# A change to a kernel

A Trainium2 kernel in raw Bass. Each change is traced through the code before it is run; then its result is given, and at the end why.

## The inputs

From the reference program:

~~~python
kernel_name = 'mk_gnn_resnorm_d4_gnn_r8_68a773'
~~~

The reference program's inputs, by name, type and shape:

~~~text
x: float32 [6250, 128]
src: int32 [106250]
dst: int32 [106250]
edge_type_8: int32 [106250]
edge_weight: float32 [106250]
L0_gnn_coef1: float32 [8, 4]
L0_gnn_bases1: float32 [4, 128, 128]
L0_gnn_loopw1: float32 [128, 128]
L0_gnn_bias1: float32 [128]
L0_gnn_coef2: float32 [8, 4]
L0_gnn_bases2: float32 [4, 128, 128]
L0_gnn_loopw2: float32 [128, 128]
L0_gnn_bias2: float32 [128]
L0_gnn_coef3: float32 [8, 4]
L0_gnn_bases3: float32 [4, 128, 128]
L0_gnn_loopw3: float32 [128, 128]
L0_gnn_bias3: float32 [128]
L1_gnn_W: float32 [128, 256]
L1_gnn_b: float32 [128]
L2_gnn_w1: float32 [8, 128, 128]
L2_gnn_sl1: float32 [128, 128]
L2_gnn_b1: float32 [128]
L2_gnn_w2: float32 [8, 128, 128]
L2_gnn_sl2: float32 [128, 128]
L2_gnn_b2: float32 [128]
L3_gnn_W: float32 [128, 256]
L3_gnn_b: float32 [128]
~~~

## The kernel

This version passes the check below. Parts that the changes do not touch are left out, as marked.

~~~python
import concourse.bass as bass
from concourse import mybir
from contextlib import ExitStack
F32 = mybir.dt.float32
BF16 = mybir.dt.bfloat16
I32 = mybir.dt.int32
ALU = mybir.AluOpType
ACT = mybir.ActivationFunctionType
# ... lines 9 to 14 stand in the diff
N_RELS = 8
N_BASES = 4
WIN = 16
KEYS = WIN * N_RELS
HALF = 8
RING = 2 * HALF
BLOCKS = 8
BLOCK = 104
# ... lines 23 to 28 stand in the diff
CHUNKS = -(-N_NODES // CHUNK)
NP = CHUNKS * CHUNK
LAST = N_NODES - (CHUNKS - 1) * CHUNK
LAG = 4
SHORT_LAG = 2
PARTS = 3
MAX_PASSES = -(-N_NODES // WIN)
# ... lines 36 to 38 left out
BUCKETS = NP // BUCKET
PADS = N_EDGES // D
ROW = D + 2
GROUP = 4
GROUPS = TILES // GROUP
DEEP = 8
ROUNDS = GROUPS // DEEP
SPAN = 2 * BUCKET
TRASH = TILES * D
MAX_SWEEPS = BUCKETS
BLOCK_EDGES = HALF * D
BLOCKS_OF = NP // D
# ... lines 51 to 53 left out
REL, MEAN = "relational", "mean"
LAYERS = [
    dict(kind=REL, src="x", lin=0, add=("x",), norm=False),
    dict(kind=REL, src="h", lin=1, add=("h",), norm=False),
    dict(kind=REL, src="h", lin=2, add=("h", "x"), norm=True),
    dict(kind=MEAN, mean=0, weighted=True, norm=True),
    dict(kind=REL, src="x", lin=3, add=(), norm=False),
    dict(kind=REL, src="h", lin=4, add=("x",), norm=True),
    dict(kind=MEAN, mean=1, weighted=False, norm=True),
]
REL_BEFORE = [sum(x["kind"] == REL for x in LAYERS[:n]) for n in range(len(LAYERS) + 1)]
MEAN_BEFORE = [sum(x["kind"] == MEAN for x in LAYERS[:n]) for n in range(len(LAYERS) + 1)]
NORM_BEFORE = [sum(x["norm"] for x in LAYERS[:n]) for n in range(len(LAYERS) + 1)]
NORMS = sum(x["norm"] for x in LAYERS)
KEPT_BEFORE = [sum(not x["norm"] for x in LAYERS[:n]) for n in range(len(LAYERS) + 1)]
# ... lines 69 to 74 left out
def edge_passes(eng, P, more, before, turn, opened=None, moved=None):
# ... lines 76 to 83 left out
def edge_chunks(nc, eng, P, more, before, turn, round_end, step, last, lag):
    def rounds(c):
        start = eng.value_load(round_end[0:1, bass.ds(c, 1)], min_val=0, max_val=TURNS)
        end = eng.value_load(round_end[0:1, bass.ds(c + 1, 1)], min_val=0, max_val=TURNS)
        with eng.If(start < end):
            with eng.Fori(0, end - start) as n:
                i = nc.s_assert_within(start + n, min_val=0, max_val=TURNS - 1,
                                       skip_runtime_bounds_check_because="rounds before end, which is TURNS at most")
# ... lines 92 to 101 left out
def sum_sweeps(eng, left, turn, opened=None, moved=None):
# ... lines 103 to 133 left out
def build(nc, x, x_cols, src, src_cols, dst, etype, weight_cols, coefs, bases, loops, rel_ws, mean_ws, biases, mean_biases, out):
    with ExitStack() as ctx:
        def sb(name, shape, dt=F32):
            return ctx.enter_context(nc.sbuf_tensor(name, shape, dt))
        def bank(name):
            return ctx.enter_context(nc.psum_tensor(name, [128, 512], F32))
        def sem(name):
            return ctx.enter_context(nc.semaphore(name))
# ... lines 142 to 148 left out
        nodes = {"x": xT, "h": hT}
# ... lines 150 to 175 left out
        ident = sb("ident", [128, 128])
# ... lines 177 to 180 left out
        unused_i = sb("unused_i", [128, 4], I32)
# ... lines 182 to 189 left out
        mean_bias = sb("mean_bias", [PARTS, 2 * D])
        bias_part = sb("bias_part", [PARTS, 2 * D], BF16)
        bias_part_f = sb("bias_part_f", [PARTS, PARTS, 2 * D])
        bias_parts = sb("bias_parts", [PARTS, 2 * D], BF16)
# ... lines 194 to 203 stand in the diff
        sums = work[:, :].rearrange("p (h r t v) -> p h r t v", h=2, r=N_RELS, v=WIN)
        hots = [onehot[:, 0:GROUP * GROUP, :].rearrange("p (g k) n -> p g k n", k=GROUP),
                work[:, :].rearrange("p (g k n) -> p g k n", g=GROUP, n=D)]
        block_hot = work[:, 0:2 * HALF * 2 * BLOCKS_OF].rearrange("p (h s w b) -> p h s w b", h=2, s=HALF, w=2)
# ... lines 208 to 210 left out
        bucket_hot = ring[0:BUCKETS, RING * D:RING * D + BLOCK_EDGES]
        ranked = ring[0:BUCKETS, RING * D + BLOCK_EDGES:RING * D + 2 * BLOCK_EDGES]
        run = sb("run", [D, BLOCK_EDGES])
        before = run[:, 0:HALF * BUCKETS].rearrange("p (s b) -> p s b", b=BUCKETS)
        starts_of = sb("starts_of", [D, RING])
        total = sb("total", [D, BUCKETS])
        below = sb("below", [D, BUCKETS])
# ... lines 218 to 251 left out
        SUM = [bank("sum0"), bank("sum1")]
        MSG = [bank("msg0"), bank("msg1")]
        LIN = [bank("lin0"), bank("lin1")]
        IOTA = bank("iota_ps")
        AGG = bank("agg")
# ... lines 257 to 259 left out
        COUNTED = LIN[0]
# ... lines 261 to 263 left out
        dve_step = sem("dve_step")
        src_cast, key_set, low_set = sem("src_cast"), sem("key_set"), sem("low_set")
        turned_in = sem("turned_in")
        tables_set = sem("tables_set")
# ... lines 268 to 273 stand in the diff
        evacuated = [sem(f"evacuated{q}") for q in range(4)]
        messaged = [sem(f"messaged{h}") for h in range(2)]
        added = sem("added")
        pass_moved = sem("pass_moved")
# ... lines 278 to 284 left out
        totals_set, totals_in = sem("totals_set"), sem("totals_in")
# ... lines 286 to 290 left out
        lanes_set = sem("lanes_set")
# ... lines 292 to 296 left out
        flats_step, settle_step = sem("flats_step"), sem("settle_step")
        scaled = [sem(f"scaled{q}") for q in range(4)]
        tagged = [sem(f"tagged{q}") for q in range(4)]
# ... lines 300 to 307 stand in the diff
        grouped = sem("grouped")
        group_added = sem("group_added")
        sweep_moved = sem("sweep_moved")
# ... lines 311 to 317 left out
        y_ready, y_kept = sem("y_ready"), sem("y_kept")
# ... lines 319 to 321 left out
        x_in = [sem(f"x_in{n}") for n in range(4)]
        rows_dma = [sem(f"rows_dma{j}") for j in range(2)]
        back_turned, x_kept = sem("back_turned"), sem("x_kept")
# ... lines 325 to 327 left out
            return l * len(range(j, CHUNKS, 2))
        OPENED = 16
        GATHER_PASS = 16 * TURNS
# ... lines 331 to 338 stand in the diff
            eng.wait_ge(rows_ready, c + (l * CHUNKS + 5))
            if l < len(LAYERS) - 1:
                eng.dma_start(tables[l % 2][cols(c), :].rearrange("(k p) d -> p k d", p=D),
                              rows[:, j, :, :]).then_inc(rows_dma[j], 16)
            elif type(c) is int and c == CHUNKS - 1:
                eng.dma_start(out[c * CHUNK:N_NODES, :], rows[0:LAST, j, 0, :]).then_inc(rows_dma[j], 16)
# ... lines 345 to 348 left out
        def _(sp):
# ... lines 350 to 353 left out
            for n, (c, c_end) in enumerate(X_LOADS):
                sp.dma_start(xT[:, c * CHUNK:c_end * CHUNK], x_cols[:, c * CHUNK:c_end * CHUNK]).then_inc(x_in[n], 16)
            sp.wait_ge(passes_set, 1)
            P = sp.value_load(passes[0:1, 0:1], min_val=1, max_val=MAX_PASSES)
            more = sp.value_load(passes[0:1, 1:2], min_val=0, max_val=MAX_PASSES - 1)
            def lend(l, n, p, between=None):
# ... lines 360 to 363 left out
                for part_of in range(QUAD):
# ... lines 365 to 371 left out
                    for first in range(D // QUAD * part_of, D // QUAD * (part_of + 1), 8):
                        _, sources = nc.values_load_multi_w_load_instructions(
                            lent_i[0:1, first:first + 8], engines=[SP], min_val=0, max_val=N_NODES - 1,
                            skip_runtime_bounds_check_because="sources are numbers of nodes")
# ... lines 376 to 380 left out
                sp.wait_ge(summed[3], free)
# ... lines 382 to 418 left out
            with sp.Fori(0, P) as p:
# ... lines 420 to 426 left out
                with sp.Fori(0, TURNS) as i:
                    k = sp.snap(count(P, p, 0, i))
                    for h in range(2):
                        _, starts = nc.values_load_multi_w_load_instructions(
                            window[0:1, bass.ds(i * RING + HALF * h, HALF)], engines=[SP], min_val=0,
                            max_val=NP - WIN,
                            skip_runtime_bounds_check_because="starts are destinations, held to NP - WIN on the chip")
                        for s in range(HALF):
# ... lines 435 to 437 left out
                            sp.dma_start(win_rows[:, HALF * h + s, :],
                                         tables[(l - 1) % 2][bass.ds(starts[s], WIN), :]).then_inc(win_in[q], 16)
                        with sp.If(i < TURNS - 1):
                            sp.wait_ge(near_ready[h], k + 2)
                            at = nc.s_assert_within(i + 1, min_val=1, max_val=TURNS - 1,
                                                    skip_runtime_bounds_check_because="the condition above")
# ... lines 444 to 446 left out
            sp.wait_ge(groups_set, 1)
            sweeps = sp.value_load(sweeps_i[0:1, 0:1], min_val=1, max_val=MAX_SWEEPS)
            with sp.Fori(0, sweeps) as p:
                n = sp.snap(p * GROUPS)
                for i in range(ROUNDS):
                    for g in range(DEEP):
                        G = DEEP * i + g
# ... lines 454 to 460 left out
            for j in range(2):
                sp.wait_ge(rows_dma[j], 16 * dma_before(len(LAYERS), j) + 16)
        @block.gpsimd
        def _(pool):
            nc.gpsimd.memset(ident[:, :], 0.0).then_inc(consts_set, 1)
# ... lines 466 to 476 left out
            nc.gpsimd.affine_select(out=ident[:, :], in_=ident[:, :], compare_op=ALU.not_equal, fill=1.0, base=0,
# ... lines 478 to 482 left out
            nc.gpsimd.iota(lane[:, :], [[0, 1]], base=0, channel_multiplier=1,
                           allow_small_or_imprecise_dtypes=True).then_inc(lanes_set, 1)
            nc.gpsimd.iota(unused_i[:, :], [[D, 4]], base=2 * TILES * D, channel_multiplier=1).then_inc(lanes_set, 1)
            nc.gpsimd.iota(first_aside[:, :], [[D, RING]], base=TRASH, channel_multiplier=1,
                           allow_small_or_imprecise_dtypes=True).then_inc(lanes_set, 1)
            nc.gpsimd.iota(edge_of[:, :], [[GROUP * D, GROUPS]], base=0, channel_multiplier=0,
# ... lines 489 to 494 stand in the diff
            more = pool.value_load(passes[0:1, 1:2], min_val=0, max_val=MAX_PASSES - 1)
            for l, layer in enumerate(LAYERS):
                r, m = REL_BEFORE[l], MEAN_BEFORE[l]
                if layer["kind"] == MEAN:
                    if m == 0:
                        for q in range(4):
                            nc.gpsimd.indirect_dma_start(
                                out=sorted_rows, out_offset=bass.IndirectOffsetOnAxis(ap=unused_i[:, q:q + 1], axis=0),
                                in_=iota[:, 0:ROW], in_offset=None).then_inc(scattered[q], 16)
                        with pool.Fori(0, P) as p:
                            k = pool.snap(count(P, p, 0, 0))
# ... lines 506 to 518 left out
                            pool.sem_inc(all_scattered, 1)
                        pool.wait_ge(groups_set, 1)
                        sweeps = pool.value_load(sweeps_i[0:1, 0:1], min_val=1, max_val=MAX_SWEEPS)
                        with pool.Fori(0, sweeps) as p:
                            n = pool.snap(p * ROUNDS)
                            for i in range(ROUNDS):
                                for g in range(DEEP):
                                    G = DEEP * i + g
# ... lines 527 to 536 left out
                    with pool.Fori(0, sweeps) as p:
                        n = pool.snap(sweeps * GROUPS + p * GROUPS)
                        for i in range(ROUNDS):
                            for g in range(DEEP):
                                G = DEEP * i + g
                                pool.wait_ge(grouped, n + (G + 1))
                                apart(pool)
                                for t in range(GROUP):
                                    at = GROUP * G + t
                                    nc.gpsimd.indirect_dma_start(
                                        out=gather_in[:, g, t, :], out_offset=None, in_=tables[(l - 1) % 2][:, :],
                                        in_offset=bass.IndirectOffsetOnAxis(ap=dst2_i[:, at:at + 1], axis=0),
                                    ).then_inc(gathered[g], 16)
                    continue
# ... lines 551 to 554 left out
                with pool.Fori(0, P) as p:
                    pool.sem_inc(pass_opened, 1)
                    k = pool.snap(count(P, p, r, 0))
                    for i in range(TURNS):
                        for h in range(2):
                            pool.wait_ge(summed[2 * h + 1], k + (i + 1))
                            apart(pool)
# ... lines 562 to 576 stand in the diff
            act.sem_inc(evacuated[2], 1)
            act.sem_inc(evacuated[3], 1)
            act.sem_inc(own_kept, 2)
            act.sem_inc(pos_kept, 1)
            act.sem_inc(acc_set, 2)
            act.sem_inc(x_kept, 2)
            for j in range(2):
                act.sem_inc(rows_dma[j], 16)
# ... lines 585 to 591 left out
            act.activation(srcT[:, :], srcT_i, ACT.Copy).then_inc(src_cast, 1)
            for n, (tile, banks) in enumerate(((keyT, SUM), (offT, MSG))):
                for b in range(2):
                    act.wait_ge(turned_in, 2 * n + b + 2)
                    act.activation(tile[:, b * 4 * BLOCK:(b + 1) * 4 * BLOCK], banks[b][:, 0:4 * BLOCK],
                                   ACT.Copy).then_inc(tables_set, 1)
            act.wait_ge(turned_in, 6)
            act.activation(coef[:, :, :, :].rearrange("p n r b -> p (n r b)"), AGG[:, 0:3 * N_RELS * N_BASES],
                           ACT.Copy).then_inc(tables_set, 1)
            act.wait_ge(weights_in, 16 * 4)
            act.dma_start(rel_w[:, :, :, :], rel_ws).then_inc(late_weights_in, 16)
# ... lines 603 to 608 stand in the diff
            def start_acc(layer, c, j):
                act.wait_ge(acc_lin, c + (REL_BEFORE[LAYERS.index(layer)] * CHUNKS + 1))
                at = cols(c) if layer is LAYERS[0] else held(c)
                act.activation(acc[:, at], LIN[j % 2][:, 0:at.size], ACT.Identity,
# ... lines 613 to 615 left out
            P = act.value_load(passes[0:1, 0:1], min_val=1, max_val=MAX_PASSES)
            more = act.value_load(passes[0:1, 1:2], min_val=0, max_val=MAX_PASSES - 1)
            for l, layer in enumerate(LAYERS):
                rel = layer["kind"] == REL
# ... lines 620 to 629 stand in the diff
                    def evacuate(i, k):
                        for h in range(2):
                            act.wait_ge(messaged[h], k + 1)
                            for q in (2 * h, 2 * h + 1):
                                act.wait_ge(summed[q], k + 1 + q % 2)
                                act.activation(
# ... lines 636 to 641 stand in the diff
                        act.wait_ge(own_turned, n + (c + 1))
                        act.activation(hT[:, cols(c)], SUM[c % 2][:, :], ACT.Copy).then_inc(own_kept, 1)
                    def tags(k, i):
                        for q in range(4):
                            four = bass.ds(i * RING + 4 * q, 4)
                            act.wait_ge(scattered[q], k * 64 + OPENED)
                            act.activation(scat[:, 4 * q:4 * q + 4, D], srcT[:, four], ACT.Copy)
                            act.activation(scat[:, 4 * q:4 * q + 4, D + 1], dstT[:, four], ACT.Copy).then_inc(tagged[q], 1)
                            if q % 2:
                                weigh_blocks(q // 2, k, i)
                    def weigh_blocks(h, k, i):
                        act.wait_ge(blocks_set[h], k + 1)
                        for t in range(HALF):
                            e = i * RING + HALF * h + t
                            last = act.activation(block_hot[:, h, t, 1, :], block_hot[:, h, t, 0, :], ACT.Copy,
                                                  scale=wgtT[:, e:e + 1])
                        last.then_inc(hot_ready[h], 1)
                    if m == 0:
                        act.wait_ge(lows_read, 2)
                        with act.Fori(0, P) as p:
                            for c in range(CHUNKS):
                                keep_own(c, p * CHUNKS)
                                for u in range(TURNS // CHUNKS):
                                    i = u + TURNS // CHUNKS * c
                                    tags(act.snap(count(P, p, 0, i)), i)
                    else:
                        for c in range(CHUNKS):
                            keep_own(c, P * CHUNKS)
                def buffer_free(c, j, n):
                    act.wait_ge(rows_dma[j], n * 16 + (16 * dma_before(l, j) + 16))
                if not layer["norm"]:
                    def rows_out(c, j, n, end):
                        if is_chunk(c - 1):
# ... lines 675 to 677 left out
                            act.activation(rows[:, 1 - j, 0:held_by, :].rearrange("p k d -> p (k d)"), LIN[1 - j][:, 0:held_by * D],
                                           ACT.Copy).then_inc(rows_ready, 1)
# ... lines 680 to 683 left out
                    continue
# ... lines 685 to 699 left out
                else:
                    for c in range(CHUNKS + 3):
                        norm_step(c, c % 2, None, None)
        @block.tensor
# ... lines 704 to 710 stand in the diff
                pe.sem_inc(expanded[q], 1)
            for h in range(2):
                pe.sem_inc(counted[h], 1)
            pe.sem_inc(pos_summed, 1)
            pe.sem_inc(grouped, DEEP)
            pe.sem_inc(turned, 2)
            pe.sem_inc(back_turned, 4)
            pe.wait_ge(consts_set, 8)
            def turn_table(tile, banks):
                for b in range(2):
                    for c in range(4):
                        last = nc.tensor.transpose(banks[b][:, c * BLOCK:(c + 1) * BLOCK], tile[:, 4 * b + c, :],
                                                   ident[0:BLOCK, 0:BLOCK])
                    last.then_inc(turned_in, 1)
# ... lines 725 to 738 left out
            def back(layer, c, j):
                n = NORM_BEFORE[LAYERS.index(layer)]
                pe.wait_ge(rows_ready, c + (LAYERS.index(layer) * CHUNKS + 5))
                pe.wait_ge(x_kept, c + (n * CHUNKS + 2))
                for s in range(blocks_of(c)):
                    last = nc.tensor.transpose(AGG[:, s * D:(s + 1) * D], rows[:, j, s, :], ident[:, :])
                last.then_inc(back_turned, 1)
            def own(layer, c, j):
                r = REL_BEFORE[LAYERS.index(layer)]
                pe.wait_ge(acc_set, c + (r * CHUNKS + 1))
                at = cols(c) if layer is LAYERS[0] else held(c)
                nc.tensor.matmul(LIN[j % 2][:, 0:at.size], loop_w[:, layer["lin"], :],
                                 nodes[layer["src"]][:, at], start=True, stop=True).then_inc(acc_lin, 1)
# ... lines 752 to 759 left out
            P = pe.value_load(passes[0:1, 0:1], min_val=1, max_val=MAX_PASSES)
            more = pe.value_load(passes[0:1, 1:2], min_val=0, max_val=MAX_PASSES - 1)
            for l, layer in enumerate(LAYERS):
                rel = layer["kind"] == REL
                r = REL_BEFORE[l]
                if rel:
                    if l == 2:
                        pe.wait_ge(totals_set, 1)
                        pe.wait_ge(pos_kept, 2 * TURNS + 1)
                        nc.tensor.matmul(AGG[:, 0:BUCKETS], ones[0:BUCKETS, :], total[0:BUCKETS, :],
                                         start=True, stop=True).then_inc(totals_in, 1)
                    if l == 0:
                        for n, (first, end) in enumerate(X_LOADS):
                            pe.wait_ge(x_in[n], 16)
                            for c in range(first, end):
                                own(layer, c, c)
                        pe.wait_ge(tables_set, 5)
                    else:
                        pe.wait_ge(rows_ready, 4 + CHUNKS * l)
                        if layer["src"] == "x":
                            pe.wait_ge(x_kept, 2 + CHUNKS * NORM_BEFORE[l])
                        else:
                            pe.wait_ge(y_kept, CHUNKS * KEPT_BEFORE[l])
                        chunk_loop(pe, lambda c, j, n: own(layer, c, j))
                    if layer["lin"] < 3:
                        W = mix_w
                        pe.wait_ge(part, layer["lin"] + 1)
# ... lines 787 to 798 stand in the diff
                    def sum_pos(i):
                        pe.wait_ge(ranked_set, i + (r * TURNS + 1))
                        pe.wait_ge(pos_kept, i + (r * TURNS + 1))
                        for t in range(HALF):
                            last = nc.tensor.matmul(AGG[:, t:t + 1], ranked[:, t * D:(t + 1) * D], ones[0:BUCKETS, 0:1],
                                                    start=True, stop=True)
                        last.then_inc(pos_summed, 1)
                    def messages_ranking(i, k):
# ... lines 807 to 821 stand in the diff
                                    last = nc.tensor.matmul(SUM[q % 2][:, t * KEYS:(t + 1) * KEYS], rows_in[:, 4 * q + t, :],
                                                            onehot[:, 4 * q + t, :], start=True, stop=True)
                                last.then_inc(summed[q], 1)
                            for q in (2 * h, 2 * h + 1):
                                pe.wait_ge(evacuated[q], k + 1 + h)
                            pe.wait_ge(added, k * RING + HALF * h + HALF)
                            for n in range(N_RELS):
                                last = nc.tensor.matmul(MSG[h][:, 0:HALF * WIN], W[:, n, :],
# ... lines 830 to 835 stand in the diff
                    def own_rows(c, n):
                        pe.wait_ge(own_kept, n + (c + 1))
                        apart(pe)
                        rows_of = SUM[c % 2]
# ... lines 840 to 842 left out
                        for s in range(SUB):
                            at = c * CHUNK + s * D
                            last = nc.tensor.matmul(rows_of[:, s * D:(s + 1) * D], xT[:, at:at + D], mean_wT[:, m, 0, :],
                                                    start=False, stop=(s == SUB - 1))
                        last.then_inc(own_turned, 1)
                    def expand(i, k):
                        for h in range(2):
                            for q in (2 * h, 2 * h + 1):
# ... lines 851 to 853 left out
                                for t in range(4):
                                    e = (4 * (q % 2) + t) * D
                                    last = nc.tensor.matmul(MSG[q % 2][:, t * D:(t + 1) * D], nearT[h][:, e:e + D],
                                                            win_rows[:, 4 * q + t, :], start=True, stop=True)
                                last.then_inc(expanded[q], 1)
                        for h in range(2):
                            pe.wait_ge(hot_ready[h], k + 1)
                            for t in range(HALF):
                                last = nc.tensor.matmul(COUNTED[:, 0:2 * BLOCKS_OF], onehot[:, HALF * h + t, :],
                                                        block_hot[:, h, t, :, :].rearrange("p w b -> p (w b)"),
                                                        start=False, stop=False)
                            last.then_inc(counted[h], 1)
                    pe.wait_ge(folded, 3)
                    if m == 0:
# ... lines 868 to 877 left out
                        pe.wait_ge(groups_set, 1)
                        sweeps = pe.value_load(sweeps_i[0:1, 0:1], min_val=1, max_val=MAX_SWEEPS)
                        left = pe.value_load(sweeps_i[0:1, 1:2], min_val=0, max_val=MAX_SWEEPS - 1)
# ... lines 881 to 884 left out
                    def add_up(i, n):
                        x0 = pe.snap(sweeps * (m * GROUPS) + n * DEEP)
                        for g in range(DEEP):
                            b, at = g // GROUP, g % GROUP
                            pe.wait_ge(group_hot, x0 + (g + 1))
                            if at == 0:
                                pe.wait_ge(group_added, x0 + (g + GROUP))
# ... lines 892 to 898 stand in the diff
                                                        start=(t == 0), stop=(t == GROUP - 1))
                            last.then_inc(grouped, 1)
                def mix_sums(c, j):
# ... lines 902 to 904 left out
                    for s in range(blocks_of(c)):
                        at = c * CHUNK + s * D
                        last = nc.tensor.matmul(LIN[j][:, s * D:(s + 1) * D], acc[:, at:at + D], mean_wT[:, m, 1, :],
                                                start=True, stop=True)
                    last.then_inc(turned, 1)
                def turn(c, j):
                    pe.wait_ge(y_ready, c + (r * CHUNKS + 1))
                    pe.wait_ge(rows_ready, c + (l * CHUNKS + 3))
                    for s in range(blocks_of(c)):
                        last = nc.tensor.transpose(LIN[j][:, s * D:(s + 1) * D], y[:, j, s * D:(s + 1) * D], ident[:, :])
                    last.then_inc(turned, 1)
# ... lines 916 to 943 left out
        def _(dve):
# ... lines 945 to 989 left out
            each = [BLOCK, CHUNKS, BLOCKS]
# ... lines 991 to 1004 left out
            P = dve.value_load(passes[0:1, 0:1], min_val=1, max_val=MAX_PASSES)
            more = dve.value_load(passes[0:1, 1:2], min_val=0, max_val=MAX_PASSES - 1)
            for l, layer in enumerate(LAYERS):
                rel = layer["kind"] == REL
                r, m = REL_BEFORE[l], MEAN_BEFORE[l]
                if rel and layer["lin"] < 3:
                    n = layer["lin"]
                    if l == 2:
                        dve.wait_ge(rank_step, 4 * TURNS + 1)
                        nc.vector.tensor_scalar(total[0:BUCKETS, :], ident[0:BUCKETS, 0:BUCKETS],
                                                run[0:BUCKETS, BLOCK_EDGES - 1:BLOCK_EDGES], None, ALU.mult).then_inc(totals_set, 1)
                    dve.wait_ge(tables_set, 5)
                    dve.wait_ge(weights_in, 16 * 4)
                    for b in range(N_BASES):
                        for e in range(N_RELS):
                            by = coef[:, n, e, b:b + 1]
# ... lines 1021 to 1033 left out
                if l == 1:
# ... lines 1035 to 1043 left out
                    link(nc.vector.tensor_scalar(mean_bias[:, :], bias_part_f[:, 0, :], ident[0:PARTS, 0:1], None, ALU.mult))
                    for n in range(1, PARTS):
                        ins = nc.vector.scalar_tensor_tensor(mean_bias[:, :], bias_part_f[:, n, :], ident[0:PARTS, n:n + 1],
# ... lines 1047 to 1049 left out
                if l == 2:
                    dve.wait_ge(totals_in, 1)
                    link(nc.vector.tensor_copy(below[:, :], AGG[:, 0:BUCKETS]))
                    link(nc.vector.scalar_tensor_tensor(before[:, 0, :], IOTA[:, NATURAL:NATURAL + BUCKETS], lane[:, 0:1],
                                                        below[:, :], ALU.is_le, ALU.mult, accum_out=upto[:, 0:1]))
                    for n in range(2):
# ... lines 1056 to 1076 stand in the diff
                    dve.wait_ge(pos_kept, 2 * TURNS + 1)
                def onehots(h, i, k):
                    dve.wait_ge(summed[2 * h + 1], k + 1)
                    each = [D, 4, KEYS]
                    for q in (2 * h, 2 * h + 1):
                        nc.vector.tensor_tensor(onehot[:, 4 * q:4 * q + 4, :], IOTA[:, 0:KEYS].unsqueeze(1).broadcast_to(each),
                                                keyT[:, bass.ds(i * RING + 4 * q, 4)].unsqueeze(2).broadcast_to(each),
                                                ALU.is_equal).then_inc(onehot_ready[q], 1)
                def adds(h, i, k):
                    _, starts = nc.values_load_multi_w_load_instructions(
                        window[0:1, bass.ds(i * RING + HALF * h, HALF)], engines=[DVE], min_val=0, max_val=NP - WIN,
                        skip_runtime_bounds_check_because="starts are destinations, held to NP - WIN on the chip")
                    dve.wait_ge(messaged[h], k + 2)
                    for s in range(HALF):
                        dve.wait_ge(added, k * RING + (RING + HALF * h + s))
                        at = bass.ds(starts[s], WIN)
# ... lines 1093 to 1114 left out
                def rank(i):
                    n = dve.snap(i + r * TURNS)
                    half = BLOCK_EDGES // 2
# ... lines 1118 to 1121 left out
                    for h in range(2):
# ... lines 1123 to 1125 left out
                        last = BLOCK_EDGES - 1 if h == 0 else half - 1
# ... lines 1127 to 1135 left out
                def settle(i):
# ... lines 1137 to 1144 left out
                    at = bass.ds(i * RING, RING)
# ... lines 1146 to 1432 left out
    sources = padded(_np.asarray(src), 0)
    sources = _np.concatenate([sources, sources[0:RING * D]])
# ... lines 1435 to 1458 left out
~~~

## The check

Each version is built for the chip and then run in the instruction-level simulator with its race detector on. The run must end, and the outputs must be finite and agree with the reference within bounds. A version can fail by a data race, a semaphore race, a deadlock, NaN or inf, wrong values, a read of memory that it has not written, or a refusal by the build. The simulator fills memory that was never written with NaN and refuses most reads of bytes that still belong to an earlier tile. The race detector takes semaphore waits and drains, with what follows from them, as order. Queue order serves between TensorE's matmuls and transposes, except in the row-tile case below; on another engine it does not order a compute instruction's write after an earlier compute instruction's read, whatever the distance. It also counts as data races, when nothing orders them, two engines on one PSUM bank and 32-partition quadrant, reads included; two matmuls from different row tiles of one tiling mode into one bank and quadrant; and two Pool instructions in which different Q7 cores both read or both write the same 16 partitions, the cores being counted from each operand's start partition. A wait on an engine's compute instruction covers its earlier compute instructions. Most reads of SBUF or PSUM bytes last written under another tensor's name are refused, padding included.

## Change 1, to the kernel above

~~~diff
--- before.py
+++ after.py
@@ -9,6 +9,7 @@
 AX = mybir.AxisListType
 DVE = mybir.EngineType.DVE
 SP = mybir.EngineType.SP
+ACTIVATION = mybir.EngineType.Activation
 D = 128
 N_NODES = 6250
 N_EDGES = 106250
@@ -23,6 +24,8 @@
 TILES = BLOCKS * BLOCK
 TURNS = TILES // RING
 QUAD = 4
+PICKED = HALF - 1
+PICKS = D // 2
 QUADS = TURNS // QUAD
 CHUNK = 512
 SUB = CHUNK // D
@@ -194,10 +197,13 @@
         ones_bf = sb("ones_bf", [PARTS, D], BF16)
         coef_row = sb("coef_row", [1, 3 * N_RELS * N_BASES])
         coef = sb("coef", [128, 3, N_RELS, N_BASES])
-        ring = sb("ring", [D, DEEP * GROUP * ROW])
+        ring = sb("ring", [D, DEEP * GROUP * ROW + D])
+        UNUSED = DEEP * GROUP * ROW
+        picks = sb("picks", [D, D])
+        picks_i = sb("picks_i", [1, PICKS], I32)
         rows_in = ring[:, 0:RING * D].rearrange("p (s d) -> p s d", d=D)
         scat = ring[:, RING * D:RING * D + RING * ROW].rearrange("p (s c) -> p s c", c=ROW)
-        group_in = ring[:, :].rearrange("p (g k c) -> p g k c", k=GROUP, c=ROW)
+        group_in = ring[:, 0:DEEP * GROUP * ROW].rearrange("p (g k c) -> p g k c", k=GROUP, c=ROW)
         gather_in = ring[:, 0:DEEP * GROUP * D].rearrange("p (g k d) -> p g k d", k=GROUP, d=D)
         onehot = sb("onehot", [D, RING, KEYS])
         work = sb("work", [D, 2 * N_RELS * HALF * WIN])
@@ -268,6 +274,7 @@
         row_read = sem("row_read")
         passes_set = sem("passes_set")
         gathered = [sem(f"gathered{s}") for s in range(RING)]
+        picks_in, picks_set, picks_turned, picks_placed = sem("picks_in"), sem("picks_set"), sem("picks_turned"), sem("picks_placed")
         lent_in, lent_landed, lent_placed = sem("lent_in"), sem("lent_landed"), sem("lent_placed")
         onehot_ready = [sem(f"onehot_ready{q}") for q in range(4)]
         summed = [sem(f"summed{q}") for q in range(4)]
@@ -300,8 +307,7 @@
         scattered = [sem(f"scattered{q}") for q in range(4)]
         pass_opened = sem("pass_opened")
         all_scattered = sem("all_scattered")
-        past_set, past_in, chunk_found, chunk_turned, groups_set = (
-            sem("past_set"), sem("past_in"), sem("chunk_found"), sem("chunk_turned"), sem("groups_set"))
+        groups_set = sem("groups_set")
         group_landed = [sem(f"group_landed{g}") for g in range(DEEP)]
         tags_read = sem("tags_read")
         group_hot = sem("group_hot")
@@ -331,8 +337,14 @@
         def count(P, p, layers_before, i):
             return P * (layers_before * TURNS) + p * TURNS + i
         rows_from = [x] + [tables[(l - 1) % 2] for l in range(1, len(LAYERS))]
-        def gathers(s):
+        def picks_in_layer(l):
+            return l != 1
+        def gathers(s, l):
+            if s == PICKED and picks_in_layer(l):
+                return 16 * (TURNS // 2 + 1)
             return GATHER_PASS - 16 * QUADS if s == RING - 1 else GATHER_PASS
+        def gathers_before(s, l):
+            return sum(gathers(s, n) for n in range(l) if LAYERS[n]["kind"] == REL)
         def apart(eng):
             eng.sem_inc(waits_passed, 1)
         def store(eng, l, c, j):
@@ -489,6 +501,7 @@
                            allow_small_or_imprecise_dtypes=True).then_inc(lanes_set, 1)
             nc.gpsimd.memset(zero[:, :], 0.0).then_inc(lanes_set, 1)
             nc.gpsimd.memset(group_end[:, 0:1], 0).then_inc(lanes_set, 1)
+            nc.gpsimd.memset(picks[:, :], 0.0).then_inc(lanes_set, 1)
             pool.wait_ge(src_in, 16)
             pool.wait_ge(passes_set, 1)
             P = pool.value_load(passes[0:1, 0:1], min_val=1, max_val=MAX_PASSES)
@@ -562,15 +575,18 @@
                             for s in range(HALF * h, HALF * (h + 1)):
                                 if s == RING - 1 and i % QUAD == QUAD - 1:
                                     continue
+                                if s == PICKED and picks_in_layer(l) and i and i % 2 == 0:
+                                    continue
                                 nc.gpsimd.indirect_dma_start(
                                     out=rows_in[:, s, :], out_offset=None, in_=rows_of[:, :],
                                     in_offset=bass.IndirectOffsetOnAxis(ap=srcT_i[:, i * RING + s:i * RING + s + 1], axis=0),
                                 ).then_inc(gathered[s], 16)
                     with pool.If(p < more):
                         pool.wait_ge(summed[3], count(P, p, r, TURNS) + 1)
+                        pool.wait_ge(picks_placed, count(P, p, r, TURNS) + 1)
                         apart(pool)
                         for h in range(2):
-                            pool.inc_swdge_sem(gathered[HALF * h:HALF * (h + 1)], [gathers(s) for s in range(HALF * h, HALF * (h + 1))],
+                            pool.inc_swdge_sem(gathered[HALF * h:HALF * (h + 1)], [gathers(s, l) for s in range(HALF * h, HALF * (h + 1))],
                                                mode="sub")
         @block.scalar
         def _(act):
@@ -603,6 +619,8 @@
             act.dma_start(mean_wT[:, :, :, :], mean_ws).then_inc(late_weights_in, 16)
             act.dma_start(mean_bias[:, :], mean_biases.partition_broadcast(PARTS)).then_inc(late_weights_in, 16)
             act.dma_start(wgtT[:, :], weight_cols).then_inc(wgt_in, 16)
+            act.dma_start(picks_i[:, :], src[(2 * RING + PICKED) * D:(2 * RING + PICKED) * D + PICKS].rearrange("(o e) -> o e", o=1))\
+               .then_inc(picks_in, 16)
             def keep_x(stage, c, bank):
                 act.wait_ge(back_turned, c + (stage * CHUNKS + 5))
                 act.activation(xT[:, held(c)], bank[:, 0:blocks_of(c) * D], ACT.Copy).then_inc(x_kept, 1)
@@ -620,10 +638,49 @@
                 r = REL_BEFORE[l]
                 if rel:
                     chunk_loop(act, lambda c, j, n: start_acc(layer, c, j))
+                    if l == 0:
+                        for n in range(4):
+                            act.wait_ge(x_in[n], 16)
+                        act.wait_ge(lanes_set, 7)
+                    elif layer["src"] == "x":
+                        act.wait_ge(x_kept, CHUNKS * NORM_BEFORE[l] + 2)
+                    else:
+                        act.wait_ge(y_kept, CHUNKS * KEPT_BEFORE[l])
                     def keep_pos(i):
                         act.wait_ge(pos_summed, i + (r * TURNS + 2))
                         act.activation(posT[:, bass.ds(i * HALF + r * (TURNS * HALF), HALF)], AGG[:, 0:HALF], ACT.Copy)\
                            .then_inc(pos_kept, 1)
+                    def list_picks(i):
+                        at = nc.s_assert_within(act.snap(i // 2 * (2 * RING * D - D) + i * PICKS + (2 * RING + PICKED) * D),
+                                                min_val=0, max_val=(TURNS * RING + PICKED) * D + PICKS,
+                                                skip_runtime_bounds_check_because="i is below TURNS")
+                        act.dma_start(picks_i[:, :], src[bass.ds(at, PICKS)].rearrange("(o e) -> o e", o=1)).then_inc(picks_in, 16)
+                    def pick(i, k, q):
+                        each = PICKS // 4
+                        if q == 0:
+                            act.wait_ge(picks_in, k * 16 + 16)
+                            apart(act)
+                            act.wait_ge(picks_turned, k + 1)
+                            apart(act)
+                        first = nc.s_assert_within(act.snap(i * PICKS - i // 2 * D), min_val=0, max_val=PICKS,
+                                                   skip_runtime_bounds_check_because="the half of a tile by the turn's parity")
+                        _, sources = nc.values_load_multi_w_load_instructions(
+                            picks_i[0:1, q * each:(q + 1) * each], engines=[ACTIVATION], min_val=0, max_val=N_NODES - 1,
+                            skip_runtime_bounds_check_because="sources are numbers of nodes")
+                        for e in range(each):
+                            last = act.activation(picks[:, bass.ds(first + (q * each + e), 1)],
+                                                  nodes[layer["src"]][:, bass.ds(sources[e], 1)], ACT.Copy)
+                        if q == 3:
+                            last.then_inc(picks_set, 1)
+                    def place(i, k):
+                        list_picks(nc.s_assert_within(act.snap(i + 1 - (i + 13) // 64 * TURNS), min_val=0, max_val=TURNS - 1,
+                                                      skip_runtime_bounds_check_because="one of the turns, the first one behind the last"))
+                        act.wait_ge(picks_turned, k + 2)
+                        act.wait_ge(summed[1], k + 2)
+                        to = nc.s_assert_within(act.snap(i // 2 * (2 * (UNUSED - PICKED * D)) + UNUSED - i * (UNUSED - PICKED * D)),
+                                                min_val=PICKED * D, max_val=UNUSED,
+                                                skip_runtime_bounds_check_because="one of two places by the turn's parity")
+                        act.activation(ring[:, bass.ds(to, D)], SUM[1][:, 0:D], ACT.Copy).then_inc(picks_placed, 1)
                     def evacuate_ranking(i, k):
                         evacuate(i, k)
                         keep_pos(i)
@@ -636,6 +693,15 @@
                                     sums[:, h, :, 4 * (q % 2):4 * (q % 2) + 4, :].rearrange("p r t v -> p t r v"),
                                     SUM[q % 2][:, :].rearrange("p (t r v) -> p t r v", t=4, v=WIN),
                                     ACT.Copy).then_inc(evacuated[q], 1)
+                                if picks_in_layer(l):
+                                    pick(i, k, q)
+                        if picks_in_layer(l):
+                            place(i, k)
+                        else:
+                            act.sem_inc(picks_set, 1)
+                            act.sem_inc(picks_turned, 1)
+                            act.sem_inc(picks_in, 16)
+                            act.sem_inc(picks_placed, 1)
                 else:
                     m = MEAN_BEFORE[l]
                     def keep_own(c, n):
@@ -704,7 +770,9 @@
         def _(pe):
             for q in (1, 3):
                 pe.sem_inc(summed[q], 1)
+            pe.sem_inc(picks_turned, 1)
             pe.sem_inc(lent_placed, 1)
+            pe.sem_inc(picks_placed, 1)
             for h in range(2):
                 pe.sem_inc(messaged[h], 1)
             for q in range(4):
@@ -787,12 +855,12 @@
                     else:
                         W = rel_w[:, layer["lin"] - 3, :, :]
                     if l == 2:
-                        pe.wait_ge(past_set, 1)
+                        pe.wait_ge(totals_set, 2)
                         nc.tensor.matmul(AGG[:, 0:2 * GROUPS], ones[0:BUCKETS, :], past.rearrange("p n g -> p (n g)"),
-                                         start=True, stop=True).then_inc(past_in, 1)
-                        pe.wait_ge(chunk_found, 1)
+                                         start=True, stop=True).then_inc(totals_in, 1)
+                        pe.wait_ge(totals_set, 3)
                         nc.tensor.matmul(AGG[0:1, 0:CHUNKS], chunk_col[:, 1:2], ident[0:CHUNKS, 0:CHUNKS],
-                                         start=True, stop=True).then_inc(chunk_turned, 1)
+                                         start=True, stop=True).then_inc(totals_in, 1)
                     def opened(p):
                         pe.wait_ge(pass_opened, P * r + p + 1)
                         apart(pe)
@@ -807,15 +875,19 @@
                         messages(i, k)
                         sum_pos(i)
                     def messages(i, k):
-                        gathers_there = pe.snap((i * 3 + 2) // QUAD * 16 + (gathers(RING - 1) * r + 16))
+                        gathers_there = pe.snap((i * 3 + 2) // QUAD * 16 + (gathers_before(RING - 1, l) + 16))
                         lent_there = pe.snap((k + 1) // QUAD * 16 + 1)
                         for h in range(2):
                             for q in (2 * h, 2 * h + 1):
                                 pe.wait_ge(onehot_ready[q], k + 1)
+                                if q == 1:
+                                    pe.wait_ge(picks_placed, k + 1)
                                 pe.wait_ge(evacuated[(q + 2) % 4], k + 1)
                                 for t in range(4):
-                                    if 4 * q + t < RING - 1:
-                                        pe.wait_ge(gathered[4 * q + t], i * 16 + (GATHER_PASS * r + 16))
+                                    if 4 * q + t == PICKED and picks_in_layer(l):
+                                        pe.wait_ge(gathered[PICKED], (i + 1) // 2 * 16 + (gathers_before(PICKED, l) + 16))
+                                    elif 4 * q + t < RING - 1:
+                                        pe.wait_ge(gathered[4 * q + t], i * 16 + (gathers_before(4 * q + t, l) + 16))
                                     else:
                                         pe.wait_ge(gathered[4 * q + t], gathers_there)
                                         pe.wait_ge(lent_placed, lent_there)
@@ -830,6 +902,9 @@
                                                         sums[:, h, n, :, :].rearrange("p t v -> p (t v)"),
                                                         start=(n == 0), stop=(n == N_RELS - 1))
                             last.then_inc(messaged[h], 1)
+                        if picks_in_layer(l):
+                            pe.wait_ge(picks_set, k + 1)
+                            nc.tensor.transpose(SUM[1][:, 0:D], picks[:, :], ident[:, :]).then_inc(picks_turned, 1)
                 else:
                     pe.wait_ge(x_kept, 2 + CHUNKS * NORM_BEFORE[l])
                     m = MEAN_BEFORE[l]
@@ -892,7 +967,7 @@
                             if m == 0:
                                 pe.wait_ge(group_landed[g], n * 16 + 16)
                             else:
-                                pe.wait_ge(gathered[g], n * 64 + (GATHER_PASS * r + 64))
+                                pe.wait_ge(gathered[g], n * 64 + (gathers_before(g, l) + 64))
                             for t in range(GROUP):
                                 row = group_in[:, g, t, 0:D] if m == 0 else gather_in[:, g, t, :]
                                 last = nc.tensor.matmul(MSG[b][:, at * D:(at + 1) * D], row, hots[b][:, at, t, :],
@@ -1056,21 +1131,21 @@
                         nc.vector.tensor_scalar(past[:, n, :], edge_of[0:BUCKETS, :], float(n * (GROUP * D - 1)),
                                                 upto[0:BUCKETS, 0:1], ALU.add, ALU.is_ge).then_inc(group_step, 1)
                     dve.wait_ge(group_step, 2)
-                    dve.sem_inc(past_set, 1)
-                    dve.wait_ge(past_in, 1)
+                    dve.sem_inc(totals_set, 1)
+                    dve.wait_ge(totals_in, 2)
                     link(nc.vector.tensor_scalar(group_low[:, :], AGG[:, 0:GROUPS], float(BUCKET), None, ALU.mult))
                     link(nc.vector.tensor_scalar(group_begun, group_low[0:CHUNKS, :], chunk_col[:, 0:1], None, ALU.is_lt))
                     link(nc.vector.tensor_reduce(chunk_col[:, 1:2], group_begun, AX.X, ALU.add))
                     link(nc.vector.scalar_tensor_tensor(group_span[:, :], AGG[0:1, GROUPS:2 * GROUPS], float(BUCKET),
                                                         group_low[0:1, :], ALU.mult, ALU.subtract))
-                    dve.sem_inc(chunk_found, 1)
+                    dve.sem_inc(totals_set, 1)
                     link(nc.vector.tensor_reduce(span2[:, 0:1], group_span[:, :], AX.X, ALU.max))
                     for n, more_nodes in enumerate((SPAN, 0)):
                         ins = nc.vector.tensor_scalar(span2_i[:, n:n + 1], span2[:, 0:1], float(more_nodes), None, ALU.add)
                     link(ins)
                     nc.vector.tensor_scalar(sweeps_i[:, :], span2_i[:, :], SPAN.bit_length() - 1, None, ALU.logical_shift_right)
                     nc.vector.tensor_copy(first_groups[:, :], group_low[0:1, :])
-                    dve.wait_ge(chunk_turned, 1)
+                    dve.wait_ge(totals_in, 3)
                     link(nc.vector.tensor_scalar(chunk_i[:, :], AGG[0:1, 0:CHUNKS], float(DEEP - 1), None, ALU.add))
                     nc.vector.tensor_scalar(group_end[:, 1:CHUNKS + 1], chunk_i[:, :], DEEP.bit_length() - 1, None,
                                             ALU.logical_shift_right).then_inc(groups_set, 1)
~~~

### Trace

1. Hunks in order.
 - Names `ACTIVATION`, `PICKED`=7 and `PICKS`=64. TILES is 832, TURNS 52, QUADS 13.
 - `ring` grows to 4160+128 columns. New `picks` [128,128] and `picks_i` [1,64]; `group_in` is bounded to 4160.
 - Four `picks_*` semaphores arrive and four `past_*`/`chunk_*` go.
 - `gathers(s, l)` and `gathers_before` are layer-aware.
 - Pool: memset of `picks`, a skipped gather, a wait on `picks_placed`.
 - ACT: a first `picks_i` DMA, then `list_picks`, `pick`, `place`, with plain increments in layer 1.
 - PE: initial increments, new `gathered` counts, a transpose into SUM[1].
 - DVE/PE: `totals_set` and `totals_in` carry three steps each.

2. Index arithmetic. `list_picks` for i=0 gives 39*128, which is tile 2*16+7 and equals the initial DMA. For i=1 it adds 64. For i=2 it gives 4096+39*128, tile 71=4*16+7. So turns i and i+1 (i even) collect slot 7 of turn i+2. `first` is 0, 64, 0, ... `to` is UNUSED for even i and 7*128 for odd i. `i + 1 - (i + 13) // 64 * TURNS` gives 51 at i=50 and 0 at i=51. Turn 50 asks for tile 839; `sources` has 832+16 tiles, so the end offset 839*128+128=107520 lies inside 108544. The bounds asserted also hold.

3. `gathered[7]` counts. Pool gathers at i=0 and odd i: 27 times, matching `TURNS // 2 + 1`. PE wants `(i + 1) // 2 * 16 + 16`: 16 at i=0, 32 at i=1, 32 at i=2, 48 at i=3, 432 at i=51. Supplies are 16, 32, 32, 48, 432. The pass-end subtraction uses the same function, and layer 1 uses 832. The layer-6 wait starts from `gathers_before(g, 6)`, the sum over layers 0, 1, 2, 4, 5. The counts agree.

4. Does slot 7 have unordered writers? An odd-turn gather waits `summed[1]` >= k+i+1; with one initial increment that means turn i-1's q=1 matmuls have read the slot. Those matmuls waited `picks_placed`, so the earlier `place` is covered. `place` at odd i waits `summed[1]` >= k+2, this turn's read, and PE had waited that gather's semaphore. At i=51 `place` writes the slot that turn 0 of the next pass gathers; `pool.wait_ge(picks_placed, count(P, p, r, TURNS) + 1)` covers it, since 1 plus one per turn reaches exactly that. Between layers, gathers read a table stored from `rows`, which ACT writes after `place` in the layers without a norm; Pool's own layer-start wait is in left-out lines.

5. The UNUSED area is columns 4160 to 4287. `scat` ends at 2048+2080=4128 and `ranked` at 4096, so nobody else uses it. Nothing reads it.

6. SUM[1]. `picks_set` follows ACT's q=3 evacuation, so `pe.wait_ge(picks_set, k + 1)` puts the transpose after that read. ACT reads it after `picks_turned` >= k+2. Turn k+1's q=1 matmul waits `picks_placed` >= k+2, which is `place` of turn k. No bank overlap follows in the loop. An fp32 identity transpose into PSUM is legal.

7. `picks`. Who writes it first? Pool's memset is the seventh `lanes_set` increment printed (lane, unused_i, first_aside, edge_of, zero, group_end, picks), and ACT waits for 7. The half not yet picked at turn 0 is therefore zero, not unwritten. Overwriting waits `picks_turned` >= k+1, the previous transpose.

8. Sources of the picks. Layer 0 reads `xT` after all `x_in`. Layers 2 and 5 read `hT` after `y_kept` 26 and 39. Layer 4 reads `xT` after `x_kept`. Each equals the layer input that the gathers take from `x` or `tables`. Later writes of those tensors come after the loops, and the transpose of the last picks precedes the wait chain.

9. Deadlock? At turn k ACT picks need `picks_turned` k+1 and `picks_in` 16(k+1), both from earlier work. PE's transpose needs only ACT's q=3 pick. `place` needs the transpose. `keep_pos` needs `sum_pos`, which follows the transpose on PE and does not need `place` of the same turn. No cycle.

10. Layer 1 increments all four by hand, keeping the per-turn counts. Could `act.sem_inc(picks_in, 16)` stand in for layer 0's last list DMA still in flight? At layer 2 turn 0 the wait equals the sum of all increments so far, so it cannot be met without that DMA. The list for turn 0 is still in `picks_i`.

11. `totals_set`: 1 before PE's first matmul, 2 after `group_step`, 3 after `group_span`; `totals_in` answers 1, 2, 3. DVE waits each answer before its next increment, so the removed semaphores' orders survive.

12. `picks_i` overwritten while read? The q=3 register loads are followed by 16 activations using the values, then `act.dma_start(picks_i...)`, before `act.wait_ge(picks_turned, k + 2)`. No printed semaphore wait stands between the loads and that DMA. The loads run on the issuing sequencer, and the activations' addresses need their results, so the machine has the values before it issues the DMA. Whether the detector counts a register load as an unordered read is not stated by the Trainium skill. This stays open as the main risk.

13. Register need: 16 loaded values at a time on ACT; SP and DVE load 8. The limit is not printed. SBUF grows by 1280 bytes per partition; the total cannot be formed. Semaphore names net to zero.

14. Weighing: counts, places, banks and values agree. The riskiest access is the `picks_i` rewrite of step 12, closed only by the sequencer having to hold the sources for `nodes[layer["src"]][:, bass.ds(sources[e], 1)]` first. A race report there is possible, not certain. The forecast is a pass.

Verdict before the run: it passes the check (chance of passing: 66 in 100).

### Result

The version failed with a semaphore race.

~~~text
SemaphoreRace: The program ends on core 0 but no engine of the core is ordered after these semaphore increments. Wait for each on core 0 before the program ends (a plain Pool drain also waits for Pool's own DMAs):
  semaphore $131 picks_in: Activation (I-58831) (incremented it to 4176)
~~~

## Trying a fix

The message says that no engine is ordered after the increment of `picks_in` to 4176 when the program ends. The first list DMA gives 16. `place` calls `list_picks` in every turn of four relational layers, and layer 1 adds 16 per turn by hand. With one pass that is 16 + 5 * 52 * 16 = 4176, so the last DMA is the list that turn 51 of layer 5 starts. `pick` at turn k waits for `k * 16 + 16`, at most 4160, and the mean layer after it never picks. The change added this DMA with no consumer at the end. A repair must wait for the full count, for any P. At the end of the Activation program this keeps every per-turn count, whereas skipping the last DMA would need a condition on it in the turn loop. The last increment of `picks_placed` sits on an activation, which waits on later Activation work cover.

~~~diff
--- before.py
+++ after.py
@@ -767,4 +767,5 @@
                     for c in range(CHUNKS + 3):
                         norm_step(c, c % 2, None, None)
+            act.wait_ge(picks_in, P * (REL_BEFORE[-1] * TURNS * 16) + 16)
         @block.tensor
         def _(pe):
~~~

The wait asks for P * 4160 + 16, which is 4176 for one pass and the sum of all increments for any P, so it is reachable and covers the last DMA. It stands behind all other Activation work and can hold up no engine. `P` is still in use in the last layer, so its register should be live. What remains is a second fault that the end check hid, such as a report on the rewrite of `picks_i`; a pass is likely. Chance of passing: 88 in 100.

The patched version passed the check.

The run confirms the missing final wait: with it the patched version passes, though it was not run on a chip. The patch cures the fault by ordering Activation after the last list DMA, and every per-turn count stays. It gives up nothing of the change, but the unused fetch remains. The same wait could stand at the end of another engine's program that holds `P`, such as SP's.

## Why change 1 failed

The rule comes from the message: some engine must be ordered after each such increment before the program ends. A wait that an earlier turn makes does not cover a DMA issued after it, and later Activation compute does not either, since a DMA completes on its own.

Before the change there was no list DMA on Activation. The version's last row stores had their own final wait, SP's on `rows_dma[j]`.

On a chip, harm is unlikely (not run): nothing reads that last list, and all of layer 6 follows it.

The trace in hindsight. Step 10 is where the count should have been finished. It checked that "the wait equals the sum of all increments so far" at layer 2 turn 0, which is right (1680 = 1680 for P = 1), and stopped there. The trace never checked whether the last fetch also had a reader.

Step 2 had already found that the list index wraps to 0 at i=51, so the last turn of layer 5 fetches for a turn that does not exist. The printed end of SP's program, with its waits on `rows_dma[j]` for both buffers, was the model to compare with: `picks_in` had no such wait.

Step 9 examined only whether waits can be met, not whether increments are waited for. Step 14's "counts, places, banks and values agree" therefore left out the end of the program for `picks_in`, and its forecast of a pass was wrong.

Step 12's open suspicion, the rewrite of `picks_i` after the register loads, is not what the message names. The patched version keeps those lines and was accepted by the check; for the chip that settles nothing.

To carry over. When a change adds a DMA that prefetches for the next turn, count its increments against the waits to the end of the last loop: a preload plus one fetch per turn leaves a final completion that no turn waits for. Some engine must be ordered after it before the program ends, here by a wait for the full count, or else the last fetch must not be issued.
